# Sandwich block (attention plus channel mix): the deferred DVE pieces of `mix` and `o_k` moved into per-call helper functions

A Trainium2 kernel in raw Bass, reviewed for correctness before it was run.

## The reference

~~~python
import numpy as np
import jax
import jax.numpy as jnp
def _softmax(x, axis=-1):
    return jax.nn.softmax(x, axis=axis)
def _gelu(x):
    return jax.nn.gelu(x, approximate=True)
def _silu(x):
    return jax.nn.silu(x)
def _sigmoid(x):
    return jax.nn.sigmoid(x)
def _layernorm(x, axis=-1, eps=1e-05):
    m = jnp.mean(x, axis=axis, keepdims=True)
    v = jnp.var(x, axis=axis, keepdims=True)
    return (x - m) / jnp.sqrt(v + eps)
def _scatter_add(tgt, idx, src, axis=0):
    return tgt.at[idx].add(src)
def _segment_sum(src, seg, n):
    return jax.ops.segment_sum(src, seg, n)
kernel_name = 'mk_sandwich_d1_jaxref_r4_83e46d'
def setup_inputs(seed: int=0):
    np.random.seed(seed)
    _w = jnp.asarray
    def _L0_attn_setup():
        import jax, jax.numpy as jnp
        import numpy as np
        D_MODEL = 256
        NUM_HEADS = 16
        HEAD_DIM = D_MODEL // NUM_HEADS
        key = jax.random.key(seed)
        ks = jax.random.split(key, 5)
        B, S = (1, 1024)
        scale = 0.02
        return {'x': jax.random.normal(ks[0], (B, S, D_MODEL), dtype=jnp.float32), 'w_q': jax.random.normal(ks[1], (D_MODEL, D_MODEL), dtype=jnp.float32) * scale, 'w_k': jax.random.normal(ks[2], (D_MODEL, D_MODEL), dtype=jnp.float32) * scale, 'w_v': jax.random.normal(ks[3], (D_MODEL, D_MODEL), dtype=jnp.float32) * scale, 'w_o': jax.random.normal(ks[4], (D_MODEL, D_MODEL), dtype=jnp.float32) * scale}
    _L0_attn_in = _L0_attn_setup()
    def _L0_ffn_setup():
        import jax, jax.numpy as jnp
        import numpy as np
        DIM = 256
        def _reference_tuple_inner(x, W_r, W_k, W_v, mu_r, mu_k):
            B, T, C = x.shape
            x_prev = jnp.concatenate([jnp.zeros((B, 1, C), x.dtype), x[:, :-1, :]], axis=1)
            xr = mu_r * x + (1.0 - mu_r) * x_prev
            xk = mu_k * x + (1.0 - mu_k) * x_prev
            r = jax.nn.sigmoid(jnp.einsum('btc,dc->btd', xr, W_r))
            k = jnp.einsum('btc,dc->btd', xk, W_k)
            k_act = jnp.square(jax.nn.relu(k))
            out = r * jnp.einsum('btc,dc->btd', k_act, W_v)
            new_state = x[:, -1, :]
            return (out, new_state)
        key = jax.random.key(seed)
        ks = jax.random.split(key, 6)
        B, T, C = (8, 512, DIM)
        x = jax.random.normal(ks[0], (B, T, C), dtype=jnp.float32)
        s = 1.0 / np.sqrt(C)
        W_r = jax.random.uniform(ks[1], (C, C), jnp.float32, -s, s)
        W_k = jax.random.uniform(ks[2], (C, C), jnp.float32, -s, s)
        W_v = jax.random.uniform(ks[3], (C, C), jnp.float32, -s, s)
        mu_r = jax.random.uniform(ks[4], (C,), jnp.float32)
        mu_k = jax.random.uniform(ks[5], (C,), jnp.float32)
        return {'x': x, 'W_r': W_r, 'W_k': W_k, 'W_v': W_v, 'mu_r': mu_r, 'mu_k': mu_k}
    _L0_ffn_in = _L0_ffn_setup()
    _d = {'L0_attn_x': _L0_attn_in['x'], 'L0_attn_w_q': _L0_attn_in['w_q'], 'L0_attn_w_k': _L0_attn_in['w_k'], 'L0_attn_w_v': _L0_attn_in['w_v'], 'L0_attn_w_o': _L0_attn_in['w_o'], 'L0_ffn_W_r': _L0_ffn_in['W_r'], 'L0_ffn_W_k': _L0_ffn_in['W_k'], 'L0_ffn_W_v': _L0_ffn_in['W_v'], 'L0_ffn_mu_r': _L0_ffn_in['mu_r'], 'L0_ffn_mu_k': _L0_ffn_in['mu_k']}
    _x0 = _d['L0_attn_x']
    _d['L0_attn_x'] = jax.random.normal(jax.random.fold_in(jax.random.key(seed), 1), (8, 1024, 256), dtype=_x0.dtype)
    del _x0
    return _d
def reference(L0_attn_x, L0_attn_w_q, L0_attn_w_k, L0_attn_w_v, L0_attn_w_o, L0_ffn_W_r, L0_ffn_W_k, L0_ffn_W_v, L0_ffn_mu_r, L0_ffn_mu_k):
    def _L0_attn_ref(x, w_q, w_k, w_v, w_o):
        import jax, jax.numpy as jnp
        import numpy as np
        D_MODEL = 256
        NUM_HEADS = 16
        HEAD_DIM = D_MODEL // NUM_HEADS
        B, S, _ = x.shape
        q = x @ w_q.T
        k = x @ w_k.T
        v = x @ w_v.T
        q = q.reshape(B, S, NUM_HEADS, HEAD_DIM)
        k = k.reshape(B, S, NUM_HEADS, HEAD_DIM)
        v = v.reshape(B, S, NUM_HEADS, HEAD_DIM)
        scale = HEAD_DIM ** (-0.5)
        scores = jnp.einsum('bqhd,bkhd->bhqk', q, k) * scale
        weights = jax.nn.softmax(scores, axis=-1)
        out = jnp.einsum('bhqk,bkhd->bqhd', weights, v)
        concat = out.reshape(B, S, D_MODEL)
        return concat @ w_o.T
    def _L0_ffn_ref(x, W_r, W_k, W_v, mu_r, mu_k):
        import jax, jax.numpy as jnp
        import numpy as np
        DIM = 256
        def _reference_tuple_inner(x, W_r, W_k, W_v, mu_r, mu_k):
            B, T, C = x.shape
            x_prev = jnp.concatenate([jnp.zeros((B, 1, C), x.dtype), x[:, :-1, :]], axis=1)
            xr = mu_r * x + (1.0 - mu_r) * x_prev
            xk = mu_k * x + (1.0 - mu_k) * x_prev
            r = jax.nn.sigmoid(jnp.einsum('btc,dc->btd', xr, W_r))
            k = jnp.einsum('btc,dc->btd', xk, W_k)
            k_act = jnp.square(jax.nn.relu(k))
            out = r * jnp.einsum('btc,dc->btd', k_act, W_v)
            new_state = x[:, -1, :]
            return (out, new_state)
        return _reference_tuple_inner(x, W_r, W_k, W_v, mu_r, mu_k)[0]
    x = L0_attn_x
    x = x + _layernorm(_L0_attn_ref(_layernorm(x, axis=-1), L0_attn_w_q, L0_attn_w_k, L0_attn_w_v, L0_attn_w_o), axis=-1)
    x = x + _layernorm(_L0_ffn_ref(_layernorm(x, axis=-1), L0_ffn_W_r, L0_ffn_W_k, L0_ffn_W_v, L0_ffn_mu_r, L0_ffn_mu_k), axis=-1)
    return x
_drawn_inputs = setup_inputs
def setup_inputs(seed=0):
    import zlib
    import numpy as np
    out = dict(_drawn_inputs(seed))
    spreads = {}
    factors = {}
    for name, (base, spread) in spreads.items():
        noise = np.random.default_rng([zlib.crc32(name.encode()), seed]).standard_normal(out[name].shape)
        drawn = base * np.exp(spread * noise) if base else spread * noise
        out[name] = jnp.asarray(drawn.astype(out[name].dtype))
    for name, factor in factors.items():
        out[name] = (out[name] * factor).astype(out[name].dtype)
    return out
~~~

## The kernel before

This version read memory that it had not written, or went out of bounds:

~~~text
RuntimeError: Attempt to read data for sbuf tensor C0 (id: 21) accessed memory that's uninitialized
~~~

~~~python
from contextlib import ExitStack
import collections
import itertools
import concourse.bass as bass
import numpy as np
from concourse import mybir
F32 = mybir.dt.float32
F32R = mybir.dt.float32r
BF16 = mybir.dt.bfloat16
I32 = mybir.dt.int32
ALU = mybir.AluOpType
ACT = mybir.ActivationFunctionType
AX = mybir.AxisListType
B, S, D, H = 8, 1024, 256, 16
EPS = 1e-5
SCALE = 0.25
RANGE = 40.0
TERMS = ((0, 0), (0, 1), (1, 0))
REST = "rest"
Q_RUNS = ((0, 0, 1), (1, 0, 2))
K_RUNS = ((0, 0, 2), (2, 0, 1))
ROWS, SHIFT = 50, 48
W_NAMES = ("wq", "wk", "wv", "wo", "wkf", "wvf", "wr")
class Engine:
    def __init__(self, sem):
        self.sem, self.n, self.queue = sem, 0, []
    def op(self, fn, *waits):
        self.n += 1
        self.queue.append((fn, waits, self.sem, 1))
        return (self.sem, self.n)
    def last(self):
        return (self.sem, self.n)
    def quiet(self, fn, *waits):
        self.queue.append((fn, waits, None, 0))
    def dma(self, fn, counter, *waits):
        counter[1] += 16
        self.queue.append((fn, waits, counter[0], 16))
        return (counter[0], counter[1])
def sandwich_kernel(nc, x, wpack, consts, out):
    with ExitStack() as ctx:
        def sb(name, shape, dt=F32):
            return ctx.enter_context(nc.sbuf_tensor(name, shape, dt))
        def sem(name):
            return ctx.enter_context(nc.semaphore(name))
        WH = sb("WH", [128, 7, 2, 256], F32R)
        WL = sb("WL", [128, 7, 2, 256], F32R)
        ident = sb("ident", [128, 128])
        mask = sb("mask", [128, 128])
        mu = sb("mu", [128, 4])
        ones = sb("ones", [128, 1])
        half = sb("half", [128, 8])
        xA = sb("xA", [128, 8, 256])
        xB = [sb(f"xB{i}", [128, 4, 256]) for i in range(2)]
        xnT = [sb(f"xnT{i}", [128, 2, 1024], F32R) for i in range(2)]
        A = sb("A", [128, 1024])
        Bf = [sb(f"B{i}", [128, 1024], F32R) for i in range(2)]
        C = [sb(f"C{i}", [128, 1024], F32R) for i in range(2)]
        Z = sb("Z", [128, 2, 516])
        CC = sb("CC", [128, 2, 16, 32])
        T = [sb(f"T{i}", [128, 512]) for i in range(2)]
        cT = [sb(f"cT{i}", [128, 1024], F32R) for i in range(2)]
        parts = [[sb(f"p{i}{j}", [128, 512])[:, :] for j in range(2)] for i in range(2)]
        parts.append([CC[:, :, :, :].rearrange("p m y r -> p (m y r)")[:, j * 512:j * 512 + 512] for j in range(2)])
        parts.append([Z[:, :, :].rearrange("p a b -> p (a b)")[:, j * 512:j * 512 + 512] for j in range(2)])
        scratch = [sb(f"scratch{i}", [128, 512]) for i in range(3)]
        QS = [sb(f"QS{i}", [128, 2, 1024], F32R) for i in range(4)]
        KS = [sb(f"KS{i}", [128, 2, 1024], F32R) for i in range(4)]
        PT = [sb(f"PT{i}", [128, 4, 512]) for i in range(2)]
        V = [sb(f"V{i}", [128, 8, 16, 17]) for i in range(2)]
        st = sb("st", [128, 8, 6])
        mv = sb("mv", [128, 8, 2])
        ve = sb("ve", [128, 8])
        rs1 = sb("rs1", [128, 8])
        sth = sb("sth", [128, 4, 6])
        mvh = sb("mvh", [128, 4, 2])
        veh = sb("veh", [128, 4])
        rsh = sb("rsh", [128, 4])
        rec = sb("rec", [128, 16])
        gsm = sb("gsm", [128, 8])
        carry = sb("carry", [128, 2])
        flag = sb("flag", [1, 1], I32)
        mx = sb("mx", [128, 32])
        PS = [ctx.enter_context(nc.psum_tensor(f"S{i}", [128, 2, 512], F32)) for i in range(2)]
        PO = ctx.enter_context(nc.psum_tensor("O", [128, 512], F32))
        PM = [ctx.enter_context(nc.psum_tensor(f"M{i}", [128, 512], F32)) for i in range(3)]
        pe, act, dve, pool = (Engine(sem(f"s_{n}")) for n in ("pe", "act", "dve", "pool"))
        sp = Engine(None)
        s_const = [sem("s_const"), 0]
        s_w = [[sem(f"s_w{i}"), 0] for i in range(4)]
        s_xa = [[sem(f"s_xa{i}"), 0] for i in range(2)]
        s_xb = [[sem(f"s_xb{i}"), 0] for i in range(2)]
        s_out = [[sem(f"s_out{i}"), 0] for i in range(2)]
        s_qk = [[sem(f"s_qk{i}"), 0] for i in range(4)]
        s_first = [[sem(f"s_first{i}"), 0] for i in range(2)]
        s_scr = [[sem(f"s_scr{i}"), 0] for i in range(4)]
        scr = nc.dram_tensor("scr", [2, 16, 2, 16, 1024], F32, kind="Internal").ap()
        scr_half = [nc.dram_tensor(f"scr{n}", [2, 8, 2, 16, 512], F32, kind="Internal").ap() for n in range(2)]
        stored, scr_read = {}, {}
        g_pe, g_dve, g_sp = sem("g_pe"), sem("g_dve"), sem("g_sp")
        state = {"xA_read": None, "qk_read": None, "ln1": {}}
        x_here = {}
        def load_xa(b):
            for g in range(2):
                x_here[b, g] = sp.dma(lambda e, g=g: e.dma_start(
                    xA[:, 4 * g:4 * g + 4, :], x[b, g * 512:g * 512 + 512, :].rearrange("(t p) c -> p t c", p=128)),
                    s_xa[g], state["xA_read"])
        load_xa(0)
        sp.dma(lambda e: e.dma_start(ident[:, :], consts[:, 0:128]), s_const)
        sp.dma(lambda e: e.dma_start(mask[:, :], consts[:, 128:256]), s_const)
        c_here = sp.dma(lambda e: e.dma_start(mu[:, :], wpack[:, 3584:3588]), s_const)
        stage = {}
        xb_flat = [xB[i][:, :, :].rearrange("p t c -> p (t c)") for i in range(2)]
        for dst, names in ((A, ("wq", "wk")), (xb_flat[0], ("wv", "wo")), (xb_flat[1], ("wkf", "wvf")),
                           (T[0], ("wr",))):
            n = W_NAMES.index(names[0])
            tok = sp.dma(lambda e, dst=dst, n=n, k=len(names): e.dma_start(
                dst[:, 0:512 * k], wpack[:, 512 * n:512 * (n + k)]), s_w[n // 2])
            for k, name in enumerate(names):
                stage[name] = (dst[:, 512 * k:512 * k + 512], tok)
        pool.op(lambda e: e.memset(ones[:, :], 1.0))
        half_set = pool.op(lambda e: e.memset(half[:, :], -0.5))
        rows_set = {}
        def shift_rows(i):
            for a in range(2):
                rows = slice(64 * a + 32, 64 * a + 64)
                t = pool.op(lambda e, rows=rows: e.memset(KS[i][rows, :, :].bitcast(F32), 1.0), pool.last())
                rows_set[i] = pool.op(lambda e, rows=rows: e.memset(QS[i][rows, :, :].bitcast(F32), 0.0), t)
        for i in range(2):
            v_ones = dve.op(lambda e, i=i: e.memset(V[i][:, :, :, 16:17], 1.0))
        po_set = dve.op(lambda e: e.memset(PO[:, :], 1.0))
        bank_free = [[], [], []]
        waiting, halfway = collections.deque(), collections.deque()
        tile = [[], []]
        now = [None, None]
        spent, due = [0.0, 0.0], [0.0]
        made = [0]
        resting = []
        class Block:
            def __init__(self, half, ready, done):
                self.half, self.ready, self.done = half, ready, done
                self.crossed = False
        def until_rest(work):
            for said in work or ():
                if said == REST:
                    resting.append(work)
                    return
        def put(a):
            cost, fn, waits = tile[a].pop(0)
            spent[a] += cost
            if tile[a]:
                pe.quiet(fn, *waits)
            else:
                now[a].token = pe.op(fn, *waits)
            if a == 0:
                for block in halfway:
                    block.crossed = True
            if not tile[a]:
                block, now[a] = now[a], None
                if a == 0:
                    halfway.append(block)
                else:
                    until_rest(block.done(block.bank, PM[block.bank], block.token))
        def begin(a, wait):
            if a == 0:
                if not waiting or len(halfway) > 1 or (halfway and now[1] is not None):
                    return False
                ready = waiting[0].ready()
                if ready is None:
                    return False
                block = waiting.popleft()
                block.bank = made[0] % 3
                made[0] += 1
                tile[0] = [(cost, fn, ()) for cost, fn in block.half(PM[block.bank], 0)]
                tile[0][0] = (*tile[0][0][:2], (*ready, *bank_free[block.bank]))
            else:
                if not halfway or not (halfway[0].crossed or wait):
                    return False
                block = halfway.popleft()
                tile[1] = [(cost, fn, ()) for cost, fn in block.half(PM[block.bank], 1)]
                if not block.crossed:
                    tile[1][0] = (*tile[1][0][:2], (block.token,))
            now[a] = block
            return True
        def pump(quota):
            due[0] += quota
            for a in range(2):
                spent[a] = max(spent[a], due[0] - 2 * quota)
            while True:
                stuck = 0
                for a in sorted(range(2), key=lambda a: spent[a]):
                    if not tile[a] and not begin(a, not tile[0]):
                        stuck += 1
                    elif spent[a] + tile[a][0][0] / 2 > due[0]:
                        stuck += 1
                    else:
                        put(a)
                        break
                if stuck == 2:
                    return
        def run_all():
            while waiting or halfway or tile[0] or tile[1] or resting:
                pump(10.0)
                again, resting[:] = resting[:], []
                for work in again:
                    until_rest(work)
        def rows_of(a):
            return slice(64 * a, 64 * a + 64)
        def feature_half(name, mt, moving):
            n = W_NAMES.index(name)
            def half(m, a):
                rows, out = rows_of(a), []
                for k, (c, (i, j)) in enumerate(itertools.product(range(2), TERMS)):
                    w = (WH, WL)[i][rows, n, c, mt * 128:mt * 128 + 128]
                    out.append((.216, lambda e, k=k, w=w, v=moving(j, c, rows): e.matmul(
                        m[:, :], w, v, start=(a == 0 and k == 0), stop=(a == 1 and k == 5))))
                return out
            return half
        def token_half(name, still):
            n = W_NAMES.index(name)
            def half(m, a):
                rows, out = rows_of(a), []
                for k, (t, c, (i, j)) in enumerate(itertools.product(range(2), range(2), TERMS)):
                    w = (WH, WL)[j][rows, n, c, :]
                    out.append((.117, lambda e, k=k, t=t, w=w, v=still(i, c, t, rows): e.matmul(
                        m[:, t * 256:t * 256 + 256], v, w, start=(a == 0 and k == 0),
                        stop=(a == 1 and k % 6 == 5), skip_group_check=True)))
                return out
            return half
        def turn_half(src):
            def half(m, a):
                rows = rows_of(a)
                return [(.109, lambda e, t=t: e.transpose(m[:, t * 128 + 64 * a:t * 128 + 64 * a + 64],
                                                          src(t, rows), ident[rows, rows])) for t in range(4)]
            return half
        scratch_free = [[], [], []]
        lent = [0]
        def borrow():
            k = lent[0] % 3
            lent[0] += 1
            return k, scratch[k], scratch_free[k]
        copier = ["act"]
        def side():
            return dve if copier[0] == "act" else pool
        def copy(dst, src, *waits):
            if copier[0] == "act":
                return act.op(lambda e: e.activation(dst, src, ACT.Copy), *waits)
            return dve.op(lambda e: e.tensor_copy(dst, src), *waits)
        v_ready = {}
        v_read = {}
        qk_ready, first_ready = {}, {}
        quad_done = {}
        part_read = [[], [], [], []]
        xnt_ready = {}
        ln1_r = {}
        def ln1_stats(b, g):
            ts = range(4 * g, 4 * g + 4)
            toks = [dve.op(lambda e, t=t: e.bn_stats(st[:, t, :], xA[:, t, :]), x_here[b, g]) for t in ts]
            for t, k in zip(ts, toks):
                d = dve.op(lambda e, t=t: e.bn_aggr(mv[:, t, :], st[:, t, :]), k)
            cols = slice(4 * g, 4 * g + 4)
            p = pool.op(lambda e, cols=cols: e.tensor_scalar(ve[:, cols], mv[:, cols, 1], EPS, None, ALU.add),
                        d, rows_set.get(3))
            ln1_r[g] = pool.op(lambda e, cols=cols: e.tensor_tensor(rs1[:, cols], ve[:, cols], half[:, cols],
                                                                    ALU.pow), p, half_set)
        def ln1_norm(b, g):
            for t in range(4 * g, 4 * g + 4):
                d = dve.op(lambda e, t=t: e.tensor_scalar(xA[:, t, :], xA[:, t, :], mv[:, t, 0:1],
                                                          rs1[:, t:t + 1], ALU.subtract, ALU.mult), ln1_r[g])
            state["ln1"][b, g] = d
        def p_turn(b, c, g):
            def ready():
                return (state["ln1"][b, g], c_here) if (b, g) in state["ln1"] else None
            def done(k, m, p):
                cols = slice(g * 512, g * 512 + 512)
                d = copy(xnT[0][:, c, cols], m[:, :], p, state["qk_read"])
                d = dve.op(lambda e: e.tensor_tensor(xnT[1][:, c, cols], m[:, :], xnT[0][:, c, cols].bitcast(F32),
                                                     ALU.subtract), d)
                bank_free[k] = [d]
                xnt_ready[b, c, g] = d
                state["xA_read"] = p
            return Block(turn_half(lambda t, rows: xA[rows, 4 * g + t, c * 128:c * 128 + 128]), ready, done)
        def xnt_of(b, g, *more):
            def ready():
                found = [xnt_ready.get((b, c, g)) for c in range(2)]
                return None if None in found else (*found, *(split_of[name] for name in more))
            return ready
        def p_qk(b, i, mt, n):
            cols = slice(n * 512, n * 512 + 512)
            def done(k, m, p):
                state["qk_read"] = p
                u = i if (b, mt, n) != (0, 0, 1) else 2 + i
                hi, lo = parts[u]
                h = copy(hi.bitcast(F32R), m[:, :], p, *part_read[u])
                d = dve.op(lambda e: e.tensor_tensor(lo.bitcast(F32R), m[:, :], hi, ALU.subtract), h)
                bank_free[k] = [d]
                for j in range(2):
                    dst = scr_half[n][i, :, j, :, :] if (b, mt) == (0, 0) else scr[i, 8 * mt:8 * mt + 8, j, :, cols]
                    tok = sp.dma(lambda e, j=j, dst=dst: e.dma_start(dst, parts[u][j]), s_scr[u],
                                 (h, d)[j], *scr_read.get(mt, []))
                part_read[u] = [tok]
                stored.setdefault((b, mt), {})[u] = tok
            return Block(feature_half(("wq", "wk")[i], mt, lambda j, c, rows: xnT[j][rows, c, cols]),
                         xnt_of(b, n, "wk"), done)
        def p_v(b, g):
            def still(i, c, t, rows):
                return xnT[i][rows, c, (2 * g + t) * 128:(2 * g + t) * 128 + 128]
            def done(k, m, p):
                d = copy(
                    V[b % 2][:, 2 * g:2 * g + 2, :, 0:16],
                    m[:, :].rearrange("p (t h r) -> p t h r", t=2, h=16), p, v_read.get(b - 2), v_ones)
                bank_free[k] = [d]
                v_ready[b, g] = d
                state["qk_read"] = p
            return Block(token_half("wv", still), xnt_of(b, g // 2, "wv"), done)
        def spread(b, qd, half=None):
            waits = [*stored[b, qd // 2].values(), quad_done.get((b - 1, qd)), rows_set[qd]]
            src, cols = scr, slice(0, 1024)
            if half is not None:
                src, cols = scr_half[half], slice(512 * half, 512 * half + 512)
            for i, (dst, runs) in enumerate(((QS, Q_RUNS), (KS, K_RUNS))):
                for a, (slot, j, n) in itertools.product(range(2), runs):
                    tok = sp.dma(lambda e, i=i, dst=dst, a=a, slot=slot, j=j, n=n: e.dma_start(
                        dst[qd][64 * a + 16 * slot:64 * a + 16 * (slot + n), :, cols].bitcast(F32),
                        src[i, 4 * qd + a:4 * qd + 4:2, j:j + n, :, :].rearrange("h j r n -> (j r) h n")),
                        s_first[qd] if half == 0 else s_qk[qd], *waits)
            if half == 0:
                first_ready[qd] = tok
            else:
                qk_ready[b, qd] = tok
                scr_read[qd // 2] = (scr_read.get(qd // 2, []) + [tok])[-2:]
        C32 = sb("C32", [32, 2, 128])
        R32 = sb("R32", [32, 2, 128])
        rows_ready = {}
        gen = [0]
        last_exp = {}
        def maxima(b, qd):
            n = gen[0]
            gen[0] += 1
            exps = list(last_exp.values())
            here = qk_ready[b, qd]
            def on_pe(e):
                for w_ in exps + [here, rows_set[qd]]:
                    e.wait_ge(w_[0], w_[1])
                for u in range(32):
                    a, p, qt = u // 16, u // 8 % 2, u % 8
                    rows = slice(64 * a, 64 * a + SHIFT)
                    if u >= 2:
                        e.wait_ge(g_dve, 35 * n + u - 1)
                    for kh in range(2):
                        ins = e.matmul(PS[u % 2][:, kh, :], QS[qd][rows, p, qt * 128:qt * 128 + 128],
                                       KS[qd][rows, p, kh * 512:kh * 512 + 512], start=True, stop=True)
                    ins.then_inc(g_pe, 1)
                e.wait_ge(g_dve, 35 * n + 32)
                e.transpose(PS[0][0:32, 0, 0:128], mx[:, 0:32], ident[:, :]).then_inc(g_pe, 1)
                e.wait_ge(g_dve, 35 * n + 35)
                e.wait_ge(g_sp, 64 * (n + 1))
            rows = C32
            tmp = R32
            def on_dve(e):
                for u in range(32):
                    e.wait_ge(g_pe, 33 * n + u + 1)
                    if u == 0 and n:
                        e.wait_ge(g_pe, 33 * n)
                    e.tensor_reduce(mx[:, u:u + 1], PS[u % 2][:, :, :], AX.XY, ALU.max).then_inc(g_dve, 1)
                e.wait_ge(g_pe, 33 * n + 33)
                if n:
                    e.wait_ge(g_sp, 64 * n)
                e.tensor_scalar(tmp[:, 0, :], PS[0][0:32, 0, 0:128], -1.0, None, ALU.mult).then_inc(g_dve, 1)
                e.wait_ge(g_dve, 35 * n + 33)
                e.tensor_copy(rows[:, 0, :].bitcast(F32R), tmp[:, 0, :]).then_inc(g_dve, 1)
                e.wait_ge(g_dve, 35 * n + 34)
                e.tensor_tensor(rows[:, 1, :].bitcast(F32R), tmp[:, 0, :], rows[:, 0, :], ALU.subtract)\
                    .then_inc(g_dve, 1)
            def on_sp(e):
                e.wait_ge(g_dve, 35 * n + 35)
                e.wait_ge(rows_set[qd][0], rows_set[qd][1])
                for a, t in itertools.product(range(2), range(2)):
                    at = 64 * a + SHIFT + t
                    e.dma_start(QS[qd][at:at + 1, :, :].bitcast(F32).rearrange("a p (q n) -> a (p q) n", n=128),
                                rows[16 * a:16 * a + 16, t, :]).then_inc(g_sp, 16)
            pe.queue.append((on_pe, "if", None, 0))
            dve.queue.append((on_dve, "if", None, 0))
            sp.queue.append((on_sp, "if", None, 0))
        exp_of, pv_of, s_of = {}, {}, {}
        steps = [(b, qd, hf, kt) for b in range(B) for hf in range(2) for qd in range(4) for kt in range(8)]
        tk = {"acc_free": po_set}
        def scores(i):
            b, qd, hf, kt = steps[i]
            if kt == 0 and (b, qd) not in rows_ready:
                rows_ready[b, qd] = True
                maxima(b, qd)
            for p in range(2):
                waits = [rows_set[qd], first_ready[qd] if b == 0 and qd < 2 else None]
                if (b, hf) != (0, 0) or qd > 1 or kt > 3:
                    waits.append(qk_ready[b, qd])
                if (i - 1, p) in exp_of:
                    waits.append(exp_of[i - 1, p])
                for a in range(2):
                    rows = slice(64 * a, 64 * a + ROWS)
                    fn = lambda e, p=p, a=a, rows=rows: e.matmul(
                        PS[p][:, a, :], KS[qd][rows, p, kt * 128:kt * 128 + 128],
                        QS[qd][rows, p, hf * 512:hf * 512 + 512], start=True, stop=True)
                    if a == 0:
                        pe.quiet(fn, *waits)
                    else:
                        s_of[i, p] = pe.op(fn)
                e_fn = lambda e, p=p: e.activation(PT[i % 2][:, 2 * p:2 * p + 2, :], PS[p][:, :, :], ACT.Exp,
                                                   scale=SCALE)
                exp_of[i, p] = act.op(e_fn, s_of[i, p], pv_of.get(i - 2))
                last_exp[p] = exp_of[i, p]
        def values(i):
            b, qd, hf, kt = steps[i]
            g = i // 8
            waits = [exp_of[i, 0], exp_of[i, 1], v_ready[b, kt // 2]]
            if kt == 0:
                waits.append(tk["acc_free"])
            for j in range(4):
                fn = lambda e, j=j: e.matmul(PO[32 * j:32 * j + 17, :], V[b % 2][:, kt, 4 * qd + j, :],
                                             PT[i % 2][:, j, :], start=(kt == 0), stop=(kt == 7))
                if j < 3:
                    pe.quiet(fn, *waits)
                    waits = []
                else:
                    pv_of[i] = pe.op(fn)
            v_read[b] = pv_of[i]
            quad_done[b, qd] = pv_of[i]
            if kt == 7:
                until_rest(quad(g, qd))
        def quad(g, qd):
            at, half = T[g % 2], qd % 2
            view = at[:, :].rearrange("p (y r) -> p y r", r=32)
            d = dve.op(lambda e: e.transpose(at[:, :], PO[:, :]), pv_of[8 * g + 7], tk.get(("T", g % 2)),
                       split_of["wr"])
            tk["acc_free"] = d
            if qd < 3:
                yield REST
            d = dve.op(lambda e: e.reciprocal(rec[:, :], view[:, :, 16]), d, tk.get("rec_read"))
            over = rec[:, :].unsqueeze(2).to_broadcast([128, 16, 16])
            d = dve.op(lambda e: e.tensor_tensor(CC[:, qd // 2, :, 16 * half:16 * half + 16], view[:, :, 0:16], over,
                                                 ALU.mult), d, tk.get("CC_read"), *part_read[2])
            tk["rec_read"] = tk["T", g % 2] = d
            if not half:
                return
            yield REST
            cols = slice(512 * (qd // 2), 512 * (qd // 2) + 512)
            d = dve.op(lambda e: e.transpose(at[:, :], CC[:, qd // 2, :, :].rearrange("p y r -> p (y r)")), d)
            tk["CC_read"] = d
            d = copy(cT[0][:, cols], at[:, :], d, tk.get("cT_read"))
            d = side().op(lambda e: e.tensor_tensor(cT[1][:, cols], at[:, :], cT[0][:, cols].bitcast(F32),
                                                    ALU.subtract), d)
            tk["T", g % 2] = tk["cT", g // 4, qd // 2] = d
        xb_ready = {}
        out_done = [None, None]
        def load_xb(u):
            b, hf = u // 2, u % 2
            xb_ready[u] = sp.dma(lambda e: e.dma_start(
                xB[hf][:, :, :], x[b, hf * 512:hf * 512 + 512, :].rearrange("(t p) c -> p t c", p=128)),
                s_xb[hf], out_done[hf], split_of["wr"])
        At = A[:, :].rearrange("p (t c) -> p t c", t=4)
        def have(*keys, more=(), queued=()):
            def ready():
                found = [tk.get(key) for key in keys]
                return None if None in found or not all(key in tk for key in queued) else (*found, *(split_of[name] for name in more))
            return ready
        def norm_stats(g, src, *ready):
            toks = [dve.op(lambda e, t=t: e.bn_stats(sth[:, 2 * g + t, :], src(t)), *ready) for t in range(2)]
            for t in range(2):
                d = dve.op(lambda e, t=t: e.bn_aggr(mvh[:, 2 * g + t, :], sth[:, 2 * g + t, :]), toks[t])
            ts = slice(2 * g, 2 * g + 2)
            p = pool.op(lambda e: e.tensor_scalar(veh[:, ts], mvh[:, ts, 1], EPS, None, ALU.add), d)
            r = pool.op(lambda e: e.tensor_tensor(rsh[:, ts], veh[:, ts], half[:, 0:2], ALU.pow), p)
            return r, d
        def normed(n, dst, src, *waits):
            return dve.op(lambda e: e.tensor_scalar(dst, src, mvh[:, n, 0:1], rsh[:, n:n + 1],
                                                    ALU.subtract, ALU.mult), *waits)
        def o_y(u, g):
            hf = u % 2
            def done(k, m, p):
                tk["cT_read"] = p
                r, d0 = norm_stats(g, lambda t: m[:, t * 256:t * 256 + 256], p)
                yield REST
                for t in range(2):
                    d = normed(2 * g + t, At[:, 2 * g + t, :], m[:, t * 256:t * 256 + 256], r, d0,
                               tk.get("A_free"))
                bank_free[k] = [d]
                ts = slice(2 * g, 2 * g + 2)
                q = side().op(lambda e: e.tensor_tensor(xB[hf][:, ts, :], xB[hf][:, ts, :], At[:, ts, :],
                                                        ALU.add), d, xb_ready[u])
                yield REST
                r, d0 = norm_stats(g, lambda t: xB[hf][:, 2 * g + t, :], q)
                yield REST
                for t in range(2):
                    n = 2 * g + t
                    d = normed(n, At[:, n, :], xB[hf][:, n, :], r, d0)
                tk["xn2", u, g] = d
            def still(i, c, t, rows):
                return cT[i][rows, c * 512 + (2 * g + t) * 128:c * 512 + (2 * g + t) * 128 + 128]
            return Block(token_half("wo", still), have(("cT", u, 0), ("cT", u, 1), more=("wr",)), done)
        def o_z(u, c):
            def done(k, m, p):
                tk["A_read"] = p
                d = copy(Z[:, c, 1:513], m[:, :], p, tk.get("Z_read"), *(part_read[3] if u == 0 else ()))
                bank_free[k] = [d]
                if u % 2 == 0:
                    d0 = dve.op(lambda e: e.memset(Z[:, c, 0:1], 0.0), tk.get("Z_read"))
                else:
                    d0 = dve.op(lambda e: e.tensor_copy(Z[:, c, 0:1], carry[:, c:c + 1]), tk["carry", c])
                tk["carry", c] = dve.op(lambda e: e.tensor_copy(carry[:, c:c + 1], Z[:, c, 512:513]), d, d0)
                tk["z", c] = [d, d0]
                if c:
                    yield from mix(u)
            return Block(turn_half(lambda t, rows: At[rows, t, c * 128:c * 128 + 128]),
                         have(("xn2", u, 0), ("xn2", u, 1)), done)
        def mix(u):
            lent_to = []
            for c in range(2):
                yield REST
                z, zp = Z[:, c, 1:513], Z[:, c, 0:512]
                cols = slice(c * 512, c * 512 + 512)
                k1, diff, f1 = borrow()
                d = dve.op(lambda e: e.tensor_tensor(diff[:, :], z, zp, ALU.subtract), *tk["z", c], *f1)
                k = dve.op(lambda e: e.scalar_tensor_tensor(
                    out=A[:, cols], in0=diff[:, :], scalar=mu[:, 2 + c:3 + c], in1=zp,
                    op0=ALU.mult, op1=ALU.add), d, tk["A_read"], c_here)
                d = copy(C[0][:, cols], A[:, cols], k, tk.get("C_read"))
                tk["xk", u, c] = side().op(lambda e: e.tensor_tensor(
                    C[1][:, cols], A[:, cols], C[0][:, cols].bitcast(F32), ALU.subtract), d)
                lent_to.append((c, k1, diff, k))
            for c, k1, diff, k in lent_to:
                yield REST
                cols = slice(c * 512, c * 512 + 512)
                k = dve.op(lambda e: e.scalar_tensor_tensor(
                    out=diff[:, :], in0=diff[:, :], scalar=mu[:, c:c + 1], in1=Z[:, c, 0:512],
                    op0=ALU.mult, op1=ALU.add), k)
                tk["mixed", c] = k
                d = copy(Bf[0][:, cols], diff[:, :], k, tk.get("B_read"))
                d = dve.op(lambda e: e.tensor_tensor(Bf[1][:, cols], diff[:, :], Bf[0][:, cols].bitcast(F32),
                                                     ALU.subtract), d)
                scratch_free[k1] = [d]
                tk["xr", u, c] = d
        def o_k(u, mt):
            def done(k, m, p):
                k1, r, f1 = borrow()
                d = dve.op(lambda e: e.tensor_scalar(r[:, :], m[:, :], 0.0, None, ALU.max), p, *f1)
                bank_free[k] = [d]
                tk["sq", mt] = k1, r, side().op(lambda e: e.tensor_tensor(r[:, :], r[:, :], r[:, :], ALU.mult), d)
                if not mt:
                    return
                for t in range(2):
                    yield REST
                    k1, r, q = tk["sq", t]
                    cols = slice(t * 512, t * 512 + 512)
                    d = copy(C[0][:, cols], r[:, :], q, p)
                    d = dve.op(lambda e: e.tensor_tensor(C[1][:, cols], r[:, :], C[0][:, cols].bitcast(F32),
                                                         ALU.subtract), d)
                    scratch_free[k1] = [d]
                    tk["kact", u, t] = d
            return Block(feature_half("wkf", mt, lambda j, c, rows: C[j][rows, c * 512:c * 512 + 512]),
                         have(("xk", u, 0), ("xk", u, 1), more=("wkf",)), done)
        def sig_of(u, g):
            if u == 2 * B - 1:
                return PT[0][:, g, :]
            return Z[:, :, :].rearrange("p a b -> p (a b)")[:, g * 512:g * 512 + 512]
        def o_r(u, g):
            def done(k, m, p):
                tk["B_read"] = p
                sg = sig_of(u, g)
                z_free = [tk["mixed", 0], tk["mixed", 1], tk["carry", 0], tk["carry", 1]]
                if u == 2 * B - 1:
                    z_free = [pv_of[len(steps) - 1]]
                d = act.op(lambda e: e.activation(sg, m[:, :], ACT.Exp, scale=-1.0), p, *z_free)
                bank_free[k] = [d]
                yield REST
                d = dve.op(lambda e: e.tensor_scalar(sg, sg, 1.0, None, ALU.add), d)
                dve.op(lambda e: e.reciprocal(sg[:, 0:256], sg[:, 0:256]), d)
                yield REST
                tk["sig", u, g] = dve.op(lambda e: e.reciprocal(sg[:, 256:512], sg[:, 256:512]), d)
            def still(i, c, t, rows):
                return Bf[i][rows, c * 512 + (2 * g + t) * 128:c * 512 + (2 * g + t) * 128 + 128]
            return Block(token_half("wr", still), have(("xr", u, 0), ("xr", u, 1), more=("wr",)), done)
        def o_v(u, g):
            b, hf = u // 2, u % 2
            def done(k, m, p):
                tk["C_read"] = p
                cols = slice(g * 512, g * 512 + 512)
                d = dve.op(lambda e: e.tensor_tensor(A[:, cols], m[:, :], sig_of(u, g), ALU.mult), p,
                           tk["sig", u, g], tk["xk", u, 0], tk["xk", u, 1])
                bank_free[k] = [d]
                tk["Z_read"] = d
                r, d0 = norm_stats(g, lambda t: At[:, 2 * g + t, :], d)
                yield REST
                for t in range(2):
                    n = 2 * g + t
                    d = normed(n, At[:, n, :], At[:, n, :], r, d0)
                ts = slice(2 * g, 2 * g + 2)
                q = side().op(lambda e: e.tensor_tensor(xB[hf][:, ts, :], xB[hf][:, ts, :], At[:, ts, :], ALU.add),
                              d)
                tk["A_free"] = q
                if u == 2 * B - 1:
                    out_done[hf] = sp.dma(lambda e: e.dma_start(
                        out[b, hf * 512 + g * 256:hf * 512 + g * 256 + 256, :].rearrange("(t p) c -> p t c", p=128),
                        xB[hf][:, ts, :]), s_out[hf], q)
                elif g == 1:
                    out_done[hf] = sp.dma(lambda e: e.dma_start(
                        out[b, hf * 512:hf * 512 + 512, :].rearrange("(t p) c -> p t c", p=128),
                        xB[hf][:, :, :]), s_out[hf], q)
            def still(i, c, t, rows):
                return C[i][rows, c * 512 + (2 * g + t) * 128:c * 512 + (2 * g + t) * 128 + 128]
            return Block(token_half("wvf", still), have(("kact", u, 0), ("kact", u, 1), more=("wvf",), queued=(("sig", u, g),)), done)
        FIRST = "V2 V3 Q10 K10 Q11 K11"
        EVEN = "T00 T10 y0 y1 T01 T11 Q00 K00 z0 z1 Q01 K01 k0 k1 r0 r1 V0 v0 v1"
        ODD = "Q10 K10 y0 y1 Q11 K11 z0 z1 V1 V2 k0 k1 r0 r1 V3 v0 v1"
        QUOTA, FIRST_QUOTA = .68, 1.3
        LN1_AT = (2, 6, 13, 16)
        SPREAD_AT = (12, 18, 26)
        def block(b, u, word):
            at = [int(d) for d in word[1:]]
            if word[0] in "TQKV":
                if b == B:
                    return
                waiting.append(p_turn(b, *at) if word[0] == "T" else p_v(b, *at) if word[0] == "V" else
                               p_qk(b, "QK".index(word[0]), *at))
            elif u >= 0:
                waiting.append({"y": o_y, "z": o_z, "k": o_k, "r": o_r, "v": o_v}[word[0]](u, *at))
        def split_weights(names):
            for name in names:
                n = W_NAMES.index(name)
                src, here = stage[name]
                hi = WH[:, n, :, :].rearrange("p a b -> p (a b)")
                lo = WL[:, n, :, :].rearrange("p a b -> p (a b)")
                d = copy(hi, src, here)
                split_of[name] = dve.op(lambda e, lo=lo, src=src, hi=hi: e.tensor_tensor(lo, src, hi.bitcast(F32),
                                                                                      ALU.subtract), d)
        split_of = {}
        for g in range(2):
            ln1_stats(0, g)
        for g in range(2):
            ln1_norm(0, g)
        split_weights(["wq", "wk"])
        for i in range(2):
            shift_rows(i)
        for words in ("T00 T10", "Q00 K00 T01 T11"):
            for word in words.split():
                block(0, 0, word)
            run_all()
        spread(0, 0, 0)
        for word in ("Q01", "K01"):
            block(0, 0, word)
        run_all()
        spread(0, 0, 1)
        load_xa(1)
        spread(0, 1, 0)
        spread(0, 1, 1)
        for i in range(2, 4):
            shift_rows(i)
        m0, m1 = PM[0], PM[1]
        for n, m in ((0, m0), (1, m1)):
            for t in range(2):
                for k in range(2):
                    wt = stage[("wq", "wk")[n]][0][:, k * 256 + t * 128:k * 256 + t * 128 + 128]
                    fn = lambda e, m=m, t=t, k=k, wt=wt: e.matmul(m[:, t * 128:t * 128 + 128], wt, wt,
                                                                  start=(k == 0), stop=(k == 1))
                    last = pe.op(fn, stage["wq"][1], *bank_free[0], *bank_free[1])
        ks, temp, fs = borrow()
        gram = temp[:, 0:256]
        for t in range(2):
            d = dve.op(lambda e, t=t: e.tensor_tensor(gram[:, t * 128:t * 128 + 128],
                                                      m0[:, t * 128:t * 128 + 128], mask[:, :], ALU.mult),
                       last, c_here, *fs)
        d = dve.op(lambda e: e.tensor_tensor(temp[:, 256:512], m1[:, 0:256], gram, ALU.mult), d)
        d = dve.op(lambda e: e.tensor_reduce(gsm[:, 0:2], temp[:, 256:512].rearrange("p (t n) -> p t n", t=2),
                                             AX.X, ALU.add), d)
        last = pe.op(lambda e: e.matmul(m0[:, 0:2], mask[:, :], gsm[:, 0:2], start=True, stop=True), d)
        lim = (RANGE / (SCALE * D)) ** 2
        d = dve.op(lambda e: e.tensor_scalar(gsm[:, 2:4], m0[:, 0:2], lim, None, ALU.is_lt), last)
        last = pe.op(lambda e: e.matmul(m1[0:1, 0:2], ones[:, :], gsm[:, 2:4], start=True, stop=True),
                     d, half_set)
        d = dve.op(lambda e: e.tensor_reduce(gsm[0:1, 4:5], m1[0:1, 0:2], AX.X, ALU.add), last)
        flagged = dve.op(lambda e: e.tensor_scalar(flag[0:1, 0:1], gsm[0:1, 4:5], 255.5, None, ALU.is_lt), d)
        bank_free[0], bank_free[1], scratch_free[ks] = [flagged], [flagged], [flagged]
        split_weights(["wv"])
        for word in ("V0", "V1"):
            block(0, 0, word)
        run_all()
        copier[0] = "dve"
        scores(0)
        for u in range(2 * B):
            b, hf = u // 2, u % 2
            if u == 0:
                for word in FIRST.split():
                    block(0, -1, word)
            for word in (EVEN, ODD)[hf].split():
                block(b + 1, u - 1, word)
            for s in range(32):
                i = 32 * u + s
                if i + 1 < len(steps):
                    scores(i + 1)
                if s == 0 and u > 0:
                    load_xb(u - 1)
                pump(FIRST_QUOTA if u == 0 and s < 8 else QUOTA)
                values(i)
                again, resting[:] = resting[:], []
                for work in again:
                    until_rest(work)
                if u == 0 and 3 <= s < 7:
                    split_weights([W_NAMES[s]])
                if (u, s) == (0, 9):
                    spread(0, 2)
                    spread(0, 3)
                if u == 0 and s in (2, 3, 4, 5):
                    (ln1_stats, ln1_norm)[s % 2](1, s // 2 - 1)
                if b + 2 < B and (hf, s) == (0, 20):
                    load_xa(b + 2)
                if hf == 1 and s in LN1_AT and b + 2 < B:
                    k = LN1_AT.index(s)
                    (ln1_stats, ln1_norm)[k % 2](b + 2, k // 2)
                if b + 1 < B and hf == 1 and s in SPREAD_AT:
                    spread(b + 1, SPREAD_AT.index(s))
            if b + 1 < B and hf == 1:
                spread(b + 1, 3)
        load_xb(2 * B - 1)
        copier[0] = "act"
        for word in "y0 y1 z0 z1 k0 k1 r0 r1 v0 v1".split():
            block(B, 2 * B - 1, word)
        run_all()
        program = ctx.enter_context(nc.Block())
        def play(e, eng):
            reg = None
            waited = {}
            for fn, waits, sm, by in eng.queue:
                if isinstance(waits, str):
                    if reg is None:
                        e.wait_ge(flagged[0], flagged[1])
                        reg = e.value_load(flag[0:1, 0:1], min_val=0, max_val=1)
                    with e.If(reg):
                        fn(e)
                    continue
                need = {}
                for wt in waits:
                    if wt is not None:
                        key = wt[0].name
                        if need.get(key, (None, 0))[1] < wt[1]:
                            need[key] = wt
                for key, wt in need.items():
                    if waited.get(key, 0) < wt[1]:
                        waited[key] = wt[1]
                        e.wait_ge(wt[0], wt[1])
                ins = fn(e)
                if sm is not None:
                    ins.then_inc(sm, by)
        @program.sync
        def _(e):
            play(e, sp)
            for c in s_scr:
                e.wait_ge(c[0], c[1])
            for hf in range(2):
                e.wait_ge(s_out[hf][0], s_out[hf][1])
        @program.gpsimd
        def _(e):
            play(e, pool)
        @program.scalar
        def _(e):
            play(e, act)
        @program.vector
        def _(e):
            play(e, dve)
        @program.tensor
        def _(e):
            play(e, pe)
def kernel(**inputs):
    import numpy as _np
    import concourse.bacc as _bacc
    from concourse import mybir as _mybir
    from concourse.bass_utils import run_bass_kernel_spmd as _run
    def rows(a, order=_np.arange(256)):
        return _np.ascontiguousarray(_np.asarray(a).T[order].reshape(2, 128, 256).transpose(1, 0, 2)).reshape(128, 512)
    names = ["L0_attn_w_q", "L0_attn_w_k", "L0_attn_w_v", "L0_attn_w_o", "L0_ffn_W_k", "L0_ffn_W_v",
             "L0_ffn_W_r"]
    mus = [_np.asarray(inputs[n]).reshape(2, 128).T for n in ("L0_ffn_mu_r", "L0_ffn_mu_k")]
    turned = _np.arange(256).reshape(2, 2, 4, 16).transpose(0, 2, 1, 3).reshape(256)
    packed = [rows(inputs[n], turned) if n == "L0_attn_w_o" else rows(inputs[n]) for n in names]
    wpack = _np.ascontiguousarray(_np.concatenate(packed + mus, axis=1))
    p = _np.arange(128)
    consts = _np.concatenate([(p[:, None] == p[None, :]), (p[:, None] // 16 == p[None, :] // 16)],
                             axis=1).astype(_np.float32)
    arrays = {"x_dram": _np.ascontiguousarray(inputs["L0_attn_x"]), "w_dram": wpack, "c_dram": consts}
    nc = _bacc.Bacc("TRN2", target_bir_lowering=False, num_devices=1, dynamic_dma_scratch_size=256)
    args = [nc.dram_tensor(n, a.shape, _mybir.dt.from_np(a.dtype), kind="ExternalInput").ap()
            for n, a in arrays.items()]
    args.append(nc.dram_tensor("out_dram", (B, S, D), _mybir.dt.float32, kind="ExternalOutput").ap())
    sandwich_kernel(nc, *args)
    r = _run(nc, [arrays], core_ids=[0])
    return _np.asarray(r.results[0]["out_dram"])
~~~

## The change

The kernel records instructions as lambdas in per-engine queues and plays them later. Post-processing of PE blocks is spread over steps by generators that yield `REST`. The change moves the loop bodies of `mix` and of `o_k`'s `done` into `for_k`, `for_r` and `part`, so each recorded lambda keeps its own `cols`, `z`, `zp`, `diff` and `r`. Both halves of `A`, `C` and `Bf` are then written, while the emission order and the waits stay the same.

~~~diff
--- before.py
+++ after.py
@@ -512,10 +512,9 @@
             return Block(turn_half(lambda t, rows: At[rows, t, c * 128:c * 128 + 128]),
                          have(("xn2", u, 0), ("xn2", u, 1)), done)
         def mix(u):
             lent_to = []
-            for c in range(2):
-                yield REST
+            def for_k(c):
                 z, zp = Z[:, c, 1:513], Z[:, c, 0:512]
                 cols = slice(c * 512, c * 512 + 512)
                 k1, diff, f1 = borrow()
                 d = dve.op(lambda e: e.tensor_tensor(diff[:, :], z, zp, ALU.subtract), *tk["z", c], *f1)
@@ -524,11 +523,10 @@
                     op0=ALU.mult, op1=ALU.add), d, tk["A_read"], c_here)
                 d = copy(C[0][:, cols], A[:, cols], k, tk.get("C_read"))
                 tk["xk", u, c] = side().op(lambda e: e.tensor_tensor(
                     C[1][:, cols], A[:, cols], C[0][:, cols].bitcast(F32), ALU.subtract), d)
-                lent_to.append((c, k1, diff, k))
-            for c, k1, diff, k in lent_to:
-                yield REST
+                lent_to.append((k1, diff, k))
+            def for_r(c, k1, diff, k):
                 cols = slice(c * 512, c * 512 + 512)
                 k = dve.op(lambda e: e.scalar_tensor_tensor(
                     out=diff[:, :], in0=diff[:, :], scalar=mu[:, c:c + 1], in1=Z[:, c, 0:512],
                     op0=ALU.mult, op1=ALU.add), k)
@@ -537,8 +535,14 @@
                 d = dve.op(lambda e: e.tensor_tensor(Bf[1][:, cols], diff[:, :], Bf[0][:, cols].bitcast(F32),
                                                      ALU.subtract), d)
                 scratch_free[k1] = [d]
                 tk["xr", u, c] = d
+            for c in range(2):
+                yield REST
+                for_k(c)
+            for c in range(2):
+                yield REST
+                for_r(c, *lent_to[c])
         def o_k(u, mt):
             def done(k, m, p):
                 k1, r, f1 = borrow()
                 d = dve.op(lambda e: e.tensor_scalar(r[:, :], m[:, :], 0.0, None, ALU.max), p, *f1)
@@ -547,15 +551,17 @@
                 if not mt:
                     return
                 for t in range(2):
                     yield REST
-                    k1, r, q = tk["sq", t]
-                    cols = slice(t * 512, t * 512 + 512)
-                    d = copy(C[0][:, cols], r[:, :], q, p)
-                    d = dve.op(lambda e: e.tensor_tensor(C[1][:, cols], r[:, :], C[0][:, cols].bitcast(F32),
-                                                         ALU.subtract), d)
-                    scratch_free[k1] = [d]
-                    tk["kact", u, t] = d
+                    part(t, p)
+            def part(t, p):
+                k1, r, q = tk["sq", t]
+                cols = slice(t * 512, t * 512 + 512)
+                d = copy(C[0][:, cols], r[:, :], q, p)
+                d = dve.op(lambda e: e.tensor_tensor(C[1][:, cols], r[:, :], C[0][:, cols].bitcast(F32),
+                                                     ALU.subtract), d)
+                scratch_free[k1] = [d]
+                tk["kact", u, t] = d
             return Block(feature_half("wkf", mt, lambda j, c, rows: C[j][rows, c * 512:c * 512 + 512]),
                          have(("xk", u, 0), ("xk", u, 1), more=("wkf",)), done)
         def sig_of(u, g):
             if u == 2 * B - 1:
~~~

## The check

The check is the build for the chip, then a run in the instruction-level simulator with its race detector on. The run must end, and the outputs must be finite and agree with the reference within bounds. The ways it can end:

A. it passes
B. a data race: two accesses to the same memory (SBUF, PSUM or DRAM) that nothing orders, a PSUM bank conflict among them
C. a semaphore race: a wait that different increments can meet, or an increment or clear that is not ordered with a wait and can change what the wait sees
D. deadlock or hang: instructions wait on each other for ever, whether the build finds the cycle, the simulator stops, or the run times out
E. NaN or inf turns up in an output or on the way
F. wrong values: finite, but they differ from the reference by more than the check allows
G. a read of memory that was never written or still holds another tile's data, or an access out of bounds
H. the build refuses the kernel: no space, an operand or instruction that the hardware rules do not allow, or a check of the builder such as low-precision accumulation
I. the chip stops the program with an error

## The review, before the run

**The repair itself.** `play` calls `fn(e)` long after recording, so a generator loop that rebinds `cols`, `diff` or `r` made both trips use the last values. That made the first trip's subtract read columns 512:1024 of `C[0]` before they were written. `for_k`, `for_r` and `part` now give each trip its own cells. The other recorded lambdas bind loop variables by default (`t=t`, `j=j`, `p=p`) or capture names assigned once. This fault is closed.

Queue order and waits are unchanged, so code beyond the first read of `C0` (loop u=1) runs for the first time.

**Checked and safe**
- `C`: `part` waits k1's `p`; `for_k` waits `C_read` from v1 of the previous half.
- `A`: `A_read`, `xk` and `A_free` are recorded before each later writer.
- `Z`/sig: `z_free` and `Z_read` cover mix, carry and sigmoid. The last half uses `PT[0]` after the last `pv_of`.
- `xB`: the load waits `out_done`; the pool add for g=0 is ordered through the later `r`.
- `CC`, `rec`, `T`, `cT`: each writer waits for its last reader.
- Shapes, dtypes and the build are the same as before, and that version reached the simulator.

**Least trusted: PSUM banks released after a rest.** `begin` copies `*bank_free[block.bank]` when a block starts. `o_y`'s `done` records the stats, executes `yield REST`, and only then emits `normed` and sets `bank_free[k] = [d]`. The resume comes after `values(i)`, once that step's `pump` has ended. If the block three places later begins in the same pump, it copies an older token.

In `EVEN`, that block after y1 is Q00 (y1, T01, T11, Q00; three banks).

Counting loop u=2 with `QUOTA` .68, measured from due − 1.36 at s=0:
- Tracing ODD u=1 ends with v1 at s=31, so the backlog clamp nearly resets both halves.
- y0 finishes on the second array half at s=2 (2.764).
- At s=4 (due 4.08) y1 has 11 of 12 matmuls on that half (4.051), and T01's first half is done (4.116).
- At s=5 (due 4.76) y1 completes at 4.168. T11's first half runs to 4.552 and T01's second half completes at 4.604.
- Now `halfway=[T11]` and `now[1] is None`, so `begin(0)` accepts Q00 in this same pump. Its `xnt_of` tokens from T00/T10 exist.

Q00 therefore waits on the token left by T00, which y1 itself already waited for. Nothing makes PE wait for y1's `bn_stats` or for `normed(..., m[:, t * 256:t * 256 + 256], r, d0)`. The `normed` reads sit behind a DVE–pool round trip, while Q00 follows a few transposes. PE overwrites the bank under VectorE's read. The Trainium skill's PSUM page says such an overlap on one bank and quadrant is a collision, to be guarded by a semaphore.

ODD is safe: K11 cannot begin before y1 is done, which is a later pump than y0's, and z0 needs `xn2`.

**Second place: scratch in the tail.** Each half borrows four times from three buffers, so k1 reuses `for_k(0)`'s `diff`. In `run_all`, `pump(10.0)` completes k0 and k1 as soon as `xk` exists, one resume before `for_r(0)`. k1's `borrow()` gets a stale `scratch_free`, and its max and square overwrite `diff`. `for_r(0)` then reads that on DVE, waiting only on its old `k`, and overwrites `r` before `part(1)`. The Trainium skill's VectorE page says queue order alone does not make such a read-after-write safe. With a lenient detector, the last 512 rows would still be wrong. In the main loop, the .68 quota puts `for_r(0)` ahead of k1.

**Numerics.** The hi/lo float32r split, the layernorms and sigmoid through exp and reciprocal look sound. No source of inf was found. No semaphore wait exceeds its increments.

A 3, B 82, C 1, D 2, E 1, F 9, G 1, H 1, I 0

Forecast: B

## The result

The version failed with a data race.

~~~text
PsumBankConflict: PSUM bank conflict (core 0): PE WRITE(M1) and the earlier PE WRITE(M1) both use PSUM bank 6, partitions 0-31, and nothing orders them: the earlier instruction is PE instruction #1261 and engine PE is only synchronized with PE instructions through #1246. PSUM collision: two Tensor Engine matmuls from different row tiles (stationary operands at SBUF partitions 0 and 64, tiling mode 64x128) write the same PSUM bank quadrant (partitions 0-127 and 0-127) without ordering. The PE array runs different row tiles of one tiling mode concurrently; on trn2 this is NRT error 1004 (PSUM_COLLISION) at 4 or more fp32 columns per matmul and silently wrong sums at 1-2 columns. Order the two with a semaphore wait, or put them on different banks. (neuron-cc's scheduler fences such pairs, in a pass concourse does not run; Tile serializes the accesses to each PSUM bank.)
Prior Instruction I-11802 :  PE Matmult out=[dt.float32@M1_set+384:[[512, 128], [1, 64]]] in=[dt.float32@ident_set:[[128, 64], [1, 64]], dt.float32@xA_set+1792:[[2048, 64], [1, 128]]] start_tensor_calc=True stop_tensor_calc=True is_transpose=True tile_size=(64, 128) tile_position=(0, 0)  update:S[s_pe]++1
Current Instruction I-11816 :  PE Matmult out=[dt.float32@M1_set+64:[[512, 128], [1, 64]]] in=[dt.float32@ident_set+8256:[[128, 64], [1, 64]], dt.float32@xA_set+132096:[[2048, 64], [1, 128]]] start_tensor_calc=True stop_tensor_calc=True is_transpose=True tile_size=(64, 128) tile_position=(64, 0) 
~~~

## The repair

A later version passed the same check. Against the failing version:

~~~diff
--- before.py
+++ after.py
@@ -138,7 +138,7 @@
         class Block:
             def __init__(self, half, ready, done):
                 self.half, self.ready, self.done = half, ready, done
-                self.crossed = False
+                self.behind = 0.0
         def until_rest(work):
             for said in work or ():
                 if said == REST:
@@ -153,7 +153,7 @@
                 now[a].token = pe.op(fn, *waits)
             if a == 0:
                 for block in halfway:
-                    block.crossed = True
+                    block.behind += cost
             if not tile[a]:
                 block, now[a] = now[a], None
                 if a == 0:
@@ -164,21 +164,21 @@
             if a == 0:
                 if not waiting or len(halfway) > 1 or (halfway and now[1] is not None):
                     return False
-                ready = waiting[0].ready()
-                if ready is None:
+                ready, free = waiting[0].ready(), bank_free[made[0] % 3]
+                if ready is None or free is None:
                     return False
                 block = waiting.popleft()
                 block.bank = made[0] % 3
+                bank_free[block.bank] = None
                 made[0] += 1
                 tile[0] = [(cost, fn, ()) for cost, fn in block.half(PM[block.bank], 0)]
-                tile[0][0] = (*tile[0][0][:2], (*ready, *bank_free[block.bank]))
+                tile[0][0] = (*tile[0][0][:2], (*ready, *free))
             else:
-                if not halfway or not (halfway[0].crossed or wait):
+                if not halfway or not (halfway[0].behind > .3 or wait):
                     return False
                 block = halfway.popleft()
                 tile[1] = [(cost, fn, ()) for cost, fn in block.half(PM[block.bank], 1)]
-                if not block.crossed:
-                    tile[1][0] = (*tile[1][0][:2], (block.token,))
+                tile[1][0] = (*tile[1][0][:2], (block.token,))
             now[a] = block
             return True
         def pump(quota):
@@ -237,7 +237,8 @@
         def borrow():
             k = lent[0] % 3
             lent[0] += 1
-            return k, scratch[k], scratch_free[k]
+            free, scratch_free[k] = scratch_free[k], None
+            return k, scratch[k], free
         copier = ["act"]
         def side():
             return dve if copier[0] == "act" else pool
@@ -562,7 +563,7 @@
                 scratch_free[k1] = [d]
                 tk["kact", u, t] = d
             return Block(feature_half("wkf", mt, lambda j, c, rows: C[j][rows, c * 512:c * 512 + 512]),
-                         have(("xk", u, 0), ("xk", u, 1), more=("wkf",)), done)
+                         have(("xk", u, 0), ("xk", u, 1), more=("wkf",), queued=(("xr", u, mt),)), done)
         def sig_of(u, g):
             if u == 2 * B - 1:
                 return PT[0][:, g, :]
~~~

## Which parts matter

Each of these was run through the same check:

- only the part of the repair at lines 167 to 168 (from `ready = waiting[0].ready()`) of the failing version: failed with a data race, as before
- only the part of the repair at lines 180 to 181 (from `if not block.crossed:`) of the failing version: failed with a data race, as before
- only the part of the repair at lines 240 to 565 (from `return k, scratch[k], scratch_free[k]`) of the failing version: failed with a data race, as before
- the repair without its part at lines 156 to 156 (from `block.crossed = True`) of the failing version: passed the check
- the repair without its part at lines 240 to 565 (from `return k, scratch[k], scratch_free[k]`) of the failing version: failed with a data race ("RaceCondition: Single-core race (core 0) / READ(scratch1) without proper synchronization with prior op WRITE(scratch1) which is DVE instruction #1743, but this READ is only synchronized with DVE instructions through #1742. / Prior Instruction I-9713 : DVE TensorTensor wait:S[s_dve]>=1742 out=[dt.float32@scratch1_set:[[512, 128], [1, 512]]] in=[dt.float32@scratch1_set:[[512, 128], [1, 512]], dt.float32@scratch1_set:[[512, 128], [1, 512]]] op=AluOpType.mult  update:S[s_dve]++1")

## Why

**The fault.** A block runs as two halves on row tiles 0 and 64 of the PE array, both writing one PSUM bank. In `begin`, this conditional wait is what orders the second half after the first:

`if not block.crossed:` / `tile[1][0] = (*tile[1][0][:2], (block.token,))`

`put` sets `block.crossed = True` as soon as a single first-half matmul of another block is issued. From then on the second half starts with no wait.

**Which block.** The prior write is at M1+384, which is `turn_half` with t=3, a=0. It reads xA+1792 = 7·256, so c=0, g=1: block T01. The current write is at M1+64 (t=0, a=1) and reads xA+64·2048+1024, tile 4 of the same block.

**Which trip.** Counting every PE matmul:
- Prologue: 138, plus 4 for `scores(0)`.
- u=0: 456. u=1: 560. Total 1158.
- In u=2, through the scores of s=4: 36. Then T00 8, T10 8, y0 24 and y1's first half 12 give 1246.
- y1's second half had begun with the token wait, so PE is synchronised exactly through #1246.
- After that the s=4 pump adds 11 matmuls of y1's second half and four of T01, giving #1261, the tool's prior instruction.
- T01 is block 46, and 46 % 3 = 1: bank M1.

At s=5, y1's last matmul leaves `now[1]` empty. T11 issues one transpose, which sets T01's `crossed`. T01's second half then starts without a wait.

The printed change does not touch these lines. The version before stopped at the unwritten C0.

**The repair.** Making `tile[1][0] = (*tile[1][0][:2], (block.token,))` unconditional orders this pair, because PE then waits for the completion of its own first half. Run alone it still failed with a data race, whose text is not printed, so it is not sufficient.

The part at lines 240 to 565 is needed for a second fault. Without it the run fails on scratch1. Borrow 0 is `gram` and 15 halves borrow four each, so the tail starts at 61. `for_k(0)` and k1 (borrow 64) both get scratch1. The printed in-place multiply on DVE is `o_k`'s square in the tail, where `side()` is DVE. The reader is not printed; `for_r(0)`, which waits only for its old `k`, fits. `queued=(("xr", u, mt),)` keeps the k block back until that read is recorded. The `None` in `borrow` looks like a guard that fails the build on a stale list. The two were not run apart.

`block.behind += cost` is not needed: without it the repair passed. It then stays 0.0, and second halves begin only through `wait`. The .3 threshold is therefore pacing.

The `bank_free` guard (`free is None`) closes the stale token that the review traced for Q00 on M0, later in the same pump. The run of lines 167 to 168 alone failed, but by its line range it lacks `bank_free[block.bank] = None`, so the guard was not armed in it. No run shows the repair without it, so whether the check needs it is open.

## On a chip

The Trainium skill's PSUM page says that two TensorE writes from different row tiles of one tiling mode into one bank and quadrant raise error 1004, or give silently wrong sums at 1–2 columns, so harm is possible. Ten other PE matmuls lie between this particular pair. Nothing shown says whether the two writes would really overlap on a chip.

## The review in hindsight

The letter was right, and the review had the right loop trip and pump, but it named a different pair of accesses. Its trace at u=2 (y1 at 11 of 12, T01's first half done, T01's second half at s=5) agrees exactly with the tool's #1246 and #1261.

The step that went past the reported fault is "T11's first half runs to 4.552 and T01's second half completes at 4.604." It did not check whether the second half was ordered after the first. Reading the `else` branch of `begin` at that point would have shown it: T11's first transpose sets `crossed`, so the second half gets no token. The halves write different columns (`t * 128 + 64 * a`) but one bank. The skill page that the review cited for VectorE against PE also states the rule for two row tiles.

The site it trusted least, the stale `bank_free` for Q00, follows from the code but comes later in PE order, and no run isolates it. Its second place was borne out: the repair without lines 240 to 565 fails on scratch1, the buffer shared by `for_k(0)` and k1 in the tail.

## What to carry to other kernels

When one accumulation or tile is split over PE row tiles that write the same PSUM bank, look for a semaphore wait between the halves on every path. Other matmuls issued in between do not by themselves count as ordering for the check. In code that records a buffer's release token only after a deferred step, check that no later borrower can read the old token first, especially in a final drain that runs with a different quota. When a fix lets a kernel run further than before, review the older code it now reaches as well as the changed lines.
